# A change to a kernel

A Trainium2 kernel in raw Bass. Each change is traced through the code before it is run; then its result is given, and at the end why.

## The inputs

From the reference program:

~~~python
kernel_name = 'mk_early_fusion_embed_d1_tok_img768_r4_fc3607'
~~~

The reference program's inputs, by name, type and shape:

~~~text
x: float32 [64, 3, 96, 96]
x_txt: int32 [64, 32]
L0_tok_W: float32 [192, 768]
L0_tok_b: float32 [192]
L0_tok_class_token: float32 [1, 192]
L0_tok_pos_embedding: float32 [37, 192]
L0_txt_tune_ids: int32 [256]
L0_txt_base_weight: float32 [50257, 192]
L0_txt_train_weight: float32 [256, 192]
L0_attn_w_qkv: float32 [576, 192]
L0_attn_b_qkv: float32 [576]
L0_attn_w_proj: float32 [192, 192]
L0_attn_b_proj: float32 [192]
L0_ffn_ln1_g: float32 [192]
L0_ffn_ln1_b: float32 [192]
L0_ffn_qkv_w: float32 [576, 192]
L0_ffn_proj_w: float32 [192, 192]
L0_ffn_proj_b: float32 [192]
L0_ffn_ln2_g: float32 [192]
L0_ffn_ln2_b: float32 [192]
L0_ffn_gate_w: float32 [8, 192]
L0_ffn_gate_b: float32 [8]
L0_ffn_w1: float32 [8, 768, 192]
L0_ffn_b1: float32 [8, 768]
L0_ffn_w2: float32 [8, 192, 768]
L0_ffn_b2: float32 [8, 192]
~~~

## The kernel

This version passes the check below. Parts that the changes do not touch are left out, as marked.

~~~python
from contextlib import ExitStack
import concourse.bass as bass
from concourse import mybir
F32 = mybir.dt.float32
F32R = mybir.dt.float32r
BF16 = mybir.dt.bfloat16
I32 = mybir.dt.int32
U32 = mybir.dt.uint32
ALU = mybir.AluOpType
ACT = mybir.ActivationFunctionType
AX_X = mybir.AxisListType.X
P = 128
BATCH, IMG, TXT = 64, 36, 32
SEQ = 1 + IMG + TXT
TOKENS = BATCH * SEQ
TILES = 36
GROUPS = TILES // 4
ROWS = TILES * P
PAD = ROWS - TOKENS
C = 192
# ... lines 21 to 37 left out
QUEUED = 1 + C
def after(eng, sem, count):
    if not isinstance(count, int) or count > 0:
        eng.wait_ge(sem, count)
# ... lines 42 to 53 left out
    def sb(self, name, shape, dt=F32):
        return self.ctx.enter_context(self.nc.sbuf_tensor(self.phase + name, shape, dt))
    def psum(self, name, shape, dt=F32):
        return self.ctx.enter_context(self.nc.psum_tensor(self.phase + name, shape, dt))
    def sem(self, name):
        self.sems.append(self.nc.alloc_semaphore(self.phase + name))
        return self.sems[-1]
RING = 6
ROUNDS = IMG // 2 // RING
def embed(nc, d, rows_d):
    with ExitStack() as ctx:
        m = Memory(nc, ctx, "emb")
        w = m.sb("tok_w", [P, 6, C])
        patch = [m.sb(f"patch{k}", [P, 6, P]) for k in range(RING)]
        place = m.sb("place", [P, IMG // 2, C])
        bias = m.sb("tok_bias", [P, C])
        emb = [m.sb(f"emb{k}", [P, C]) for k in range(RING)]
        cls = m.sb("cls", [BATCH, 2, C])
        zero = m.sb("zero", [P, C])
        ids = m.sb("ids", [P, 16], I32)
        idf = m.sb("idf", [P, 16])
        tune = m.sb("tune", [P, TUNE], I32)
# ... lines 76 to 82 left out
        row = m.sb("row", [P, 16], I32)
        base = m.sb("base", [P, 16, C])
        train = m.sb("train", [P, 16, C])
        acc = [m.psum(f"emb_acc{k}", [P, 512]) for k in range(RING)]
        w_in, place_in, cls_in, ids_in = (m.sem(x) for x in ("w_in", "place_in", "cls_in", "ids_in"))
        patch_in = [m.sem(f"patch_in{k}") for k in range(RING)]
        place_done, cls_done, zero_done = m.sem("place_done"), m.sem("cls_done"), m.sem("zero_done")
        acc_done, emb_done = m.sem("acc_done"), m.sem("emb_done")
        stored = [m.sem(f"stored{k}") for k in range(RING)]
# ... lines 92 to 95 left out
        with nc.Block() as block:
            @block.sync
            def _(sp):
# ... lines 99 to 104 left out
                for half in range(2):
                    sp.dma_start(place[64 * half:64 * half + 64, :, :],
                                 d["pos"][1 + half:1 + half + 35:2, :].partition_broadcast(64)).then_inc(place_in, 16)
                sp.dma_start(bias[:, :], d["tok_b"].partition_broadcast(P)).then_inc(place_in, 16)
                for k in range(2, RING):
# ... lines 110 to 115 left out
                with sp.Fori(0, ROUNDS - 1) as i:
                    for k in range(RING):
                        sp.wait_ge(acc_done, RING * i + 1 + k)
                        load(RING * i + RING + k, k)
                        store(RING * i + k, k, RING * i + 1 + k)
                for t in range(RING * (ROUNDS - 1), RING * ROUNDS):
                    store(t, t % RING, t + 1)
                for k in range(RING):
# ... lines 124 to 155 left out
            def _(pe):
# ... lines 157 to 163 left out
                for k in range(RING):
                    tile(k, 1, 0)
                with pe.Fori(1, ROUNDS) as i:
                    for k in range(RING):
                        tile(k, i + 1, RING * (i - 1) + k + 1)
            @block.vector
            def _(dve):
# ... lines 171 to 187 left out
                dve.tensor_tensor(place[:, :, :], place[:, :, :],
# ... lines 189 to 192 left out
                def tile(t, k, n, stores):
                    dve.wait_ge(acc_done, n)
                    after(dve, stored[k], stores)
                    dve.tensor_tensor(emb[k][:, :], acc[k][:, 0:C],
                                      place[:, bass.ds(t, 1), :].rearrange("p a c -> p (a c)"),
                                      ALU.add).then_inc(emb_done, 1)
                for k in range(RING):
                    tile(k, k, 1 + k, 0)
                with dve.Fori(1, ROUNDS) as i:
                    for k in range(RING):
                        tile(RING * i + k, k, RING * i + 1 + k, 32 * i)
# ... lines 204 to 242 left out
def first_norm(nc, d, rows_d, h, x_all):
    with ExitStack() as ctx:
# ... lines 245 to 250 left out
        rows_in = [m.sem(f"rows_in{g}") for g in range(GROUPS)]
# ... lines 252 to 254 left out
        with nc.Block() as block:
            @block.sync
            def _(sp):
                sp.dma_start(ident[:, :], d["ident"]).then_inc(ident_in, 16)
                for g in range(GROUPS):
                    sp.dma_start(h[:, 4 * g:4 * g + 4, :],
                                 rows_d[512 * g:512 * g + 512, :].rearrange("(t p) c -> p t c", p=P)).then_inc(rows_in[g], 16)
                for g in range(GROUPS):
# ... lines 263 to 265 left out
            def _(dve):
# ... lines 267 to 274 left out
                def group(g):
                    stats(g)
                    apply(g - 1)
                    hold(dve, xn_done, 4 * g, n.turn)
                    norm_inverse(dve, n, g + 1)
                stats(0)
                norm_inverse(dve, n, 1)
                group(1)
                with dve.Fori(2, GROUPS) as g:
                    group(g)
                apply(GROUPS - 1)
            @block.scalar
            def _(act):
                def group(g):
                    norm_root(act, n, g + 1)
                    act.wait_ge(t_done, g + 1)
                    act.activation(x_all[:, 0, bass.ds(512 * g, 512)], ta[:, :], ACT.Copy).then_inc(ta_out, 1)
                    act.activation(x_all[0:CB, 1, bass.ds(512 * g, 512)], tb[0:CB, :], ACT.Copy).then_inc(tb_out, 1)
                group(0)
                with act.Fori(1, GROUPS) as g:
                    group(g)
            @block.tensor
            def _(pe):
                pe.wait_ge(ident_in, 16)
                def group(g):
                    after(pe, ta_out, g)
                    after(pe, tb_out, g)
                    for k in range(4):
                        pe.wait_ge(xn_done, 4 * g + k + 1)
                        pe.transpose(ta[:, P * k:P * k + P], xn[k][:, 0:P], ident[:, :])
                        mm = pe.transpose(tb[0:CB, P * k:P * k + P], xn[k][:, P:C], ident[:, :])
                    mm.then_inc(t_done, 1)
                group(0)
                with pe.Fori(1, GROUPS) as g:
                    group(g)
# ... lines 310 to 318 left out
def attention(nc, d, parts_d, x_all, ot_all, w_name, bias_name, rope):
    with ExitStack() as ctx:
# ... lines 321 to 379 left out
        with nc.Block() as block:
            @block.sync
            def _(sp):
# ... lines 383 to 431 left out
                run(sp.Fori, pair)
            @block.scalar
            def _(act):
# ... lines 435 to 512 left out
                run(act.Fori, pair)
            @block.gpsimd
            def _(pool):
# ... lines 516 to 538 left out
                with pool.Fori(1, CHUNKS // 2) as i:
# ... lines 540 to 542 left out
            def _(dve):
# ... lines 544 to 571 left out
                def negmax(g, place):
                    dve.wait_ge(s_done, g + 1)
                    half, b2 = place % 2, place // 2
# ... lines 575 to 623 left out
                run(dve.Fori, pair)
# ... lines 625 to 627 left out
            def _(pe):
# ... lines 629 to 710 left out
                run(pe.Fori, pair)
# ... lines 712 to 723 left out
def in_pairs(fori, group):
    group(1, 1)
    group(2, 0)
    with fori(2, GROUPS // 2) as i:
        group(2 * i - 1, 1)
        group(2 * i, 0)
    group(GROUPS - 2, 1)
    group(GROUPS - 1, 0)
def between(nc, d, h, ot_all, x_all, kept_d):
    with ExitStack() as ctx:
# ... lines 734 to 748 left out
        with nc.Block() as block:
            @block.sync
            def _(sp):
                sp.dma_start(wp[:, :, :], d["proj1_w"]).then_inc(w_in, 16)
                load_heads(sp, ots, ots_in, acc_done, ot_all, 0)
                sp.dma_start(ident[:, :], d["ident"]).then_inc(const_in, 16)
                for j, name in enumerate(("ln1_g", "ln1_b")):
                    sp.dma_start(gain[:, j:j + 1], d[name][0:P].rearrange("(p a) -> p a", a=1)).then_inc(const_in, 16)
                    sp.dma_start(gain[0:CB, 2 + j:3 + j], d[name][P:C].rearrange("(p a) -> p a", a=1)).then_inc(const_in, 16)
                def group(g, last=False):
                    if not last:
                        load_heads(sp, ots, ots_in, acc_done, ot_all, g + 1)
                    sp.wait_ge(hp_done, 4 * g + 4)
                    sp.dma_start(kept_d[bass.ds(512 * g, 512), :].rearrange("(t p) c -> p t c", p=P), hp[:, :, :]).then_inc(kept, 16)
                with sp.Fori(0, GROUPS - 1) as g:
                    group(g)
                group(GROUPS - 1, True)
                sp.wait_ge(kept, 16 * GROUPS)
            @block.vector
            def _(dve):
                hs = [hp[:, k, :] for k in range(4)]
                def rows_of(g):
                    return [tile_of(h, 4 * g + k) for k in range(4)]
                def add(g):
                    after(dve, kept, 16 * g)
                    after(dve, y_done, 4 * g)
                    for k in range(4):
                        dve.wait_ge(acc_done, 4 * g + k + 1)
                        dve.tensor_tensor(hs[k], acc[k][:, 0:C], rows_of(g)[k], ALU.add).then_inc(hp_done, 1)
                    norm_stats(dve, n1, hs, g + 1, hp_done)
                    norm_inverse(dve, n1, g + 1)
                def second(g):
                    after(dve, t_done, g)
                    norm_apply(dve, n2, [x[:, :] for x in xn], rows_of(g), g + 1, xn_done)
                def first(g):
                    norm_apply(dve, n1, rows_of(g), hs, g + 1, y_done)
                    after(dve, xn_done, 4 * g)
                    norm_stats(dve, n2, rows_of(g), g + 1, y_done)
                    norm_inverse(dve, n2, g + 1)
                def group(g):
                    add(g)
                    second(g - 1)
                    first(g)
                add(0)
                first(0)
                group(1)
                with dve.Fori(2, GROUPS) as g:
                    group(g)
                second(GROUPS - 1)
            @block.scalar
            def _(act):
                act.wait_ge(const_in, 16 * 5)
                def group(g):
                    norm_root(act, n2, g + 1)
                    if not (isinstance(g, int) and g == GROUPS - 1):
                        norm_root(act, n1, g + 2)
                    act.wait_ge(t_done, g + 1)
                    act.activation(x_all[:, 0, bass.ds(512 * g, 512)], ta[:, :], ACT.Identity, scale=gain[:, 0:1], bias=gain[:, 1:2]).then_inc(t_out, 1)
                    act.activation(x_all[0:CB, 1, bass.ds(512 * g, 512)], tb[0:CB, :], ACT.Identity, scale=gain[0:CB, 2:3], bias=gain[0:CB, 3:4]).then_inc(t_out, 1)
                norm_root(act, n1, 1)
                group(0)
                with act.Fori(1, GROUPS - 1) as g:
                    group(g)
                group(GROUPS - 1)
            @block.tensor
            def _(pe):
                pe.wait_ge(w_in, 16)
                def transposes(g):
                    after(pe, t_out, 2 * g)
                    for k in range(4):
                        pe.wait_ge(xn_done, 4 * g + k + 1)
                        pe.transpose(ta[:, P * k:P * k + P], xn[k][:, 0:P], ident[:, :])
                        mm = pe.transpose(tb[0:CB, P * k:P * k + P], xn[k][:, P:C], ident[:, :])
                    mm.then_inc(t_done, 1)
                def group(g):
                    project_heads(pe, ots, ots_in, acc, acc_done, wp, g + 1, hp_done)
                    transposes(g - 1)
                for g in range(2):
                    project_heads(pe, ots, ots_in, acc, acc_done, wp, g, hp_done)
                pe.wait_ge(const_in, 16 * 5)
                group(1)
                with pe.Fori(2, GROUPS - 1) as g:
# ... lines 831 to 836 stand in the diff
        ident = m.sb("ident", [P, P])
        wp = m.sb("wp", [P, 3, C])
        gain = m.sb("gain", [P, 4])
        gate_a = m.sb("gate_a", [P, EXPERTS])
        gate_c = m.sb("gate_c", [CB, EXPERTS])
        gate_b = m.sb("gate_b", [P, EXPERTS])
        trif = m.sb("trif", [P, P])
        tri = m.sb("tri", [P, P], BF16)
        ones = m.sb("ones", [P, P], BF16)
        eight = m.sb("eight", [P, EXPERTS])
        region = m.sb("region", [P, EXPERTS])
        valid = m.sb("valid", [P, TILES])
        dump = m.sb("dump", [P, TILES, 2])
        ots = [m.sb(f"ots{k}", [P, 3, P]) for k in range(4)]
        xp = m.sb("xp", [P, 4, C])
# ... lines 852 to 859 stand in the diff
        lg = m.sb("lg", [P, 4, EXPERTS])
        v8 = m.sb("v8", [P, 4, EXPERTS])
        i8 = m.sb("i8", [P, 4, EXPERTS], U32)
        idf = m.sb("idf", [P, 4, 2])
        mb = m.sb("mb", [P, 4, EXPERTS], BF16)
        seen_f = m.sb("seen_f", [P, EXPERTS])
        seen = m.sb("seen", [P, EXPERTS], BF16)
# ... lines 867 to 873 stand in the diff
        tb = m.psum("tb", [P, 512])
        lg_ps = m.psum("lg_ps", [P, 512])
        rk_ps = m.psum("rk_ps", [P, 512])
        const_in = m.sem("const_in")
        w_in = m.sem("w_in")
        N_CONST = 14
        ots_in = [m.sem(f"ots_in{k}") for k in range(4)]
        (acc_done, z1_done, xp_done, hk_in, sum_done, z_done, t_done, z_out, lg_done, lg_out, top, pick, seen_done,
         rank_done, slot, prep) = (m.sem(x) for x in (
# ... lines 883 to 889 stand in the diff
            def _(sp):
                def const(dst, src):
                    sp.dma_start(dst, src).then_inc(const_in, 16)
                sp.dma_start(wp[:, :, :], d["proj2_w"]).then_inc(w_in, 16)
                load_heads(sp, ots, ots_in, acc_done, ot_all, 0)
                const(ident[:, :], d["ident"])
                const(result_row[:, :, :], d["result_row"])
                for j, name in enumerate(("ln2_g", "ln2_b")):
                    const(gain[:, j:j + 1], d[name][0:P].rearrange("(p a) -> p a", a=1))
                    const(gain[0:CB, 2 + j:3 + j], d[name][P:C].rearrange("(p a) -> p a", a=1))
                const(gate_a[:, :], d["gate_wT"][0:P, :])
                const(gate_c[:, :], d["gate_wT"][P:C, :])
                const(gate_b[:, :], d["gate_b"].partition_broadcast(P))
                const(trif[:, :], d["tri"])
                const(eight[:, :], d["eight"])
                const(region[:, :], d["region"])
                const(valid[:, :], d["valid"])
                const(dump[:, :, :], d["dump"])
                def group(g, last=False):
                    if not last:
                        load_heads(sp, ots, ots_in, acc_done, ot_all, g + 1)
                    after(sp, sum_done, g)
                    sp.dma_start(hk[:, :, :], kept_d[bass.ds(512 * g, 512), :].rearrange("(t p) c -> p t c", p=P)).then_inc(hk_in, 16)
                group(0)
                with sp.Fori(1, GROUPS - 1) as g:
                    group(g)
                group(GROUPS - 1, True)
            @block.gpsimd
            def _(pool):
                pool.memset(ones[:, :], 1.0).then_inc(prep, 1)
                def send(g, k):
                    pool.wait_ge(z1_done, 3 * g + 3)
                    hold(pool, slot, 4 * g + 4, pool_turn)
                    for j in range(8):
                        z = (z0, z1)[j % 2][k]
# ... lines 925 to 933 stand in the diff
                dve.memset(seen[:, :], 0.0).then_inc(prep, 1)
                xs = [xp[:, k, :] for k in range(4)]
                def rows_and_stats(g):
                    rows = [tile_of(h, 4 * g + k) for k in range(4)]
                    after(dve, z_done, 4 * g)
                    after(dve, sum_done, g)
                    for k in range(4):
                        dve.wait_ge(acc_done, 4 * g + k + 1)
                        dve.tensor_tensor(xs[k], acc[k][:, 0:C], rows[k], ALU.add).then_inc(xp_done, 1)
# ... lines 943 to 949 stand in the diff
                    dve.wait_ge(hk_in, 16 * (g + 1))
                    dve.tensor_tensor(h[:, bass.ds(4 * g, 4), :], hk[:, :, :], xp[:, :, :], ALU.add).then_inc(sum_done, 1)
                def choose(g):
                    dve.wait_ge(lg_done, g + 1)
                    dve.tensor_tensor(lg[:, :, :], lg_ps[:, 0:32].rearrange("p (k e) -> p k e", e=EXPERTS),
                                      gate_b[:, :].unsqueeze(1).to_broadcast([P, 4, EXPERTS]), ALU.add).then_inc(lg_out, 1)
                    hold(dve, lg_out, g + 1, n.turn)
                    for k in range(4):
                        dve.max(v8[:, k, :], lg[:, k, :]).then_inc(top, 1)
                    hold(dve, top, 8 * g + 4, n.turn)
                    for k in range(4):
                        dve.max_index(i8[:, k, :], v8[:, k, :], lg[:, k, :]).then_inc(top, 1)
                    dve.tensor_copy(top2[:, bass.ds(4 * g, 4), :], v8[:, :, 0:2]).then_inc(pick, 1)
                    dve.wait_ge(top, 8 * g + 8)
                    dve.tensor_copy(idf[:, :, :], i8[:, :, 0:2]).then_inc(pick, 1)
                    dve.wait_ge(pick, 5 * g + 2)
                    for j in range(2):
                        dve.tensor_tensor(picked[:, :, j, :], eight[:, :].unsqueeze(1).to_broadcast([P, 4, EXPERTS]),
                                          idf[:, :, j:j + 1].to_broadcast([P, 4, EXPERTS]), ALU.is_equal).then_inc(pick, 1)
                    dve.wait_ge(pick, 5 * g + 4)
                    v = valid[:, bass.ds(4 * g, 4)]
                    dve.tensor_tensor(picked[:, :, :, :].rearrange("p t j e -> p t (j e)"), picked[:, :, :, :].rearrange("p t j e -> p t (j e)"),
                                      v.unsqueeze(2).to_broadcast([P, 4, 16]), ALU.mult).then_inc(pick, 1)
                    dve.wait_ge(pick, 5 * g + 5)
                    after(dve, rank_done, g)
                    dve.tensor_tensor(mb[:, :, :], picked[:, :, 0, :], picked[:, :, 1, :], ALU.add).then_inc(seen_done, 1)
                def place(g, k):
                    dve.wait_ge(seen_done, 2 * g + 1)
                    dve.tensor_reduce(group_sum[:, :], mb[:, :, :].rearrange("p k e -> p e k"), AX_X, ALU.add).then_inc(slot, 1)
                    dve.wait_ge(rank_done, g + 1)
                    dve.tensor_tensor(rank[:, :, :], rk_ps[:, 0:32].rearrange("p (k e) -> p k e", e=EXPERTS),
                                      region[:, :].unsqueeze(1).to_broadcast([P, 4, EXPERTS]), ALU.add).then_inc(slot, 1)
                    dve.wait_ge(slot, 4 * g + 2)
                    dve.tensor_tensor(seen_f[:, :], seen_f[:, :], group_sum[:, :], ALU.add).then_inc(lg_out_2, 1)
                    for j in range(2):
                        dve.tensor_tensor(prod[:, :, j, :], picked[:, :, j, :], rank[:, :, :], ALU.mult).then_inc(prod_done, 1)
# ... lines 986 to 992 stand in the diff
                                      dump[:, bass.ds(4 * g, 4), :], ALU.add).then_inc(slot, 1)
                lg_out_2, prod_done = m.sem("seen_sum"), m.sem("prod_done")
                rows_and_stats(0)
                normalized(0, 0)
                dve.wait_ge(const_in, 16 * N_CONST)
                dve.tensor_copy(tri[:, :], trif[:, :]).then_inc(prep, 1)
# ... lines 999 to 1007 stand in the diff
                dve.tensor_copy(counts[:, :], rk_ps[:, 64:64 + EXPERTS]).then_inc(prep, 1)
                dve.wait_ge(prep, 5)
            @block.scalar
            def _(act):
                def group(g, k):
# ... lines 1013 to 1019 stand in the diff
                    after(act, lg_done, g)
                    act.activation(za[:, :], ta[:, :], ACT.Identity, scale=gain[:, 0:1], bias=gain[:, 1:2]).then_inc(z_out, 1)
                    act.activation(zb[:, :], tb[0:CB, :], ACT.Identity, scale=gain[0:CB, 2:3], bias=gain[0:CB, 3:4]).then_inc(z_out, 1)
# ... lines 1023 to 1029 stand in the diff
                def transposes(g, b2):
                    after(pe, z_out, 2 * g)
                    for k in range(4):
                        pe.wait_ge(z_done, 4 * g + k + 1)
                        pe.transpose(ta[:, P * k:P * k + P], z0[b2][:, k, 1:1 + P], ident[:, :])
                        mm = pe.transpose(tb[0:CB, P * k:P * k + P], z0[b2][:, k, 1 + P:QUEUED], ident[:, :])
                    mm.then_inc(t_done, 1)
                def logits(g):
                    pe.wait_ge(z_out, 2 * g + 2)
                    after(pe, lg_out, g)
                    for k in range(4):
                        o = lg_ps[:, EXPERTS * k:EXPERTS * k + EXPERTS]
                        pe.matmul(o, za[:, P * k:P * k + P], gate_a[:, :], start=True, stop=False)
                        mm = pe.matmul(o, zb[:, P * k:P * k + P], gate_c[:, :], start=False, stop=True)
                    mm.then_inc(lg_done, 1)
                def count(g):
                    pe.wait_ge(seen_done, 2 * g + 1)
                    after(pe, slot, 4 * g)
                    for k in range(4):
                        o = rk_ps[:, EXPERTS * k:EXPERTS * k + EXPERTS]
                        pe.matmul(o, tri[:, :], mb[:, k, :], start=True, stop=False)
                        for j in range(k):
                            pe.matmul(o, ones[:, :], mb[:, j, :], start=False, stop=False)
                        mm = pe.matmul(o, ones[:, :], seen[:, :], start=False, stop=True)
                    mm.then_inc(rank_done, 1)
                project_heads(pe, ots, ots_in, acc, acc_done, wp, 0, xp_done)
                project_heads(pe, ots, ots_in, acc, acc_done, wp, 1, xp_done)
                pe.wait_ge(const_in, 16 * N_CONST)
                pe.wait_ge(prep, 4)
                def group(g, k):
# ... lines 1060 to 1072 stand in the diff
                pe.wait_ge(seen_done, 2 * GROUPS)
                pe.wait_ge(slot, 4 * GROUPS)
                pe.matmul(rk_ps[:, 64:64 + EXPERTS], ones[:, :], seen[:, :], start=True, stop=True).then_inc(rank_done, 1)
def plan(nc, d, queue_d, keep, shares, table):
    top2, counts = keep
    with ExitStack() as ctx:
        m = Memory(nc, ctx, "plan")
        eight = m.sb("eight", [P, EXPERTS])
        region = m.sb("region", [P, EXPERTS])
        number = m.sb("number", [P, TUNE])
        cf = m.sb("cf", [P, EXPERTS])
        ci = m.sb("ci", [P, EXPERTS], I32)
        ct = m.sb("ct", [P, EXPERTS], I32)
        tiles = m.sb("tiles", [P, EXPERTS])
        end = [m.sb(f"end{k}", [P, EXPERTS]) for k in range(2)]
        begin = m.sb("begin", [P, EXPERTS])
        fill = m.sb("fill", [P, EXPERTS], I32)
        tn = m.sb("tn", [P, MOE_TILES])
        cmp = m.sb("cmp", [P, MOE_TILES, EXPERTS])
        te = m.sb("te", [P, MOE_TILES])
        hot = m.sb("hot", [P, MOE_TILES, EXPERTS])
        first = m.sb("first", [P, MOE_TILES])
        real = m.sb("real", [P, MOE_TILES])
        local = m.sb("local", [P, MOE_TILES])
        base = m.sb("base", [P, MOE_TILES])
        diff = m.sb("diff", [P, TILES])
        ex = m.sb("ex", [P, TILES])
        den = m.sb("den", [P, TILES])
        filler = m.sb("filler", [P, 4, C])
        filler_row = m.sb("filler_row", [P, EXPERTS + 2, 4])
        surplus_row = m.sb("surplus_row", [P, MOE_TILES])
        const_in, rows_in, step, ex_done, diff_done = (
            m.sem(x) for x in ("const_in", "rows_in", "step", "ex_done", "diff_done"))
        filled = [m.sem(f"filled{k}") for k in range(2)]
        table_done = m.sem("table_done")
        def fill_rows(eng, start, e):
            rows = queue_d[bass.ds(start, SLOTS), :].rearrange("(t p) c -> p t c", p=P)
            eng.dma_start(rows[:, :, 1:QUEUED], filler[:, :, :]).then_inc(filled[e % 2], 16)
            eng.dma_start(rows[:, :, 0:1], filler_row[:, e, :].unsqueeze(2), allow_slow_non_contiguous=True).then_inc(filled[e % 2], 16)
        def fill_queues(eng, k):
            eng.wait_ge(rows_in, 32)
            eng.wait_ge(table_done, 1)
            fill_rows(eng, SURPLUS + SLOTS * k, EXPERTS + k)
            eng.wait_ge(table_done, 2)
            for e in range(k, EXPERTS, 2):
                start = eng.value_load(fill[0:1, e:e + 1], min_val=e * REGION, max_val=e * REGION + TOKENS)
                fill_rows(eng, start, e)
            eng.wait_ge(filled[k], 16 * (EXPERTS + 2))
        with nc.Block() as block:
            @block.sync
            def _(sp):
                sp.dma_start(eight[:, :], d["eight"]).then_inc(const_in, 16)
                sp.dma_start(region[:, :], d["region"]).then_inc(const_in, 16)
                sp.dma_start(number[:, :], d["number"]).then_inc(const_in, 16)
                sp.dma_start(filler_row[:, :, :], d["filler_row"]).then_inc(rows_in, 16)
                sp.dma_start(surplus_row[:, :], d["surplus_row"]).then_inc(rows_in, 16)
                fill_queues(sp, 0)
            @block.scalar
            def _(act):
                act.wait_ge(diff_done, 1)
                act.activation(ex[:, :], diff[:, :], ACT.Exp).then_inc(ex_done, 1)
                fill_queues(act, 1)
            @block.vector
            def _(dve):
                said = [0]
                def then(ins):
                    said[0] += 1
                    ins.then_inc(step, 1)
                    dve.wait_ge(step, said[0])
                dve.tensor_tensor(diff[:, :], top2[:, :, 1], top2[:, :, 0], ALU.subtract).then_inc(diff_done, 1)
                dve.memset(filler[:, :, :], 0.0).then_inc(table_done, 1)
                dve.wait_ge(const_in, 48)
                then(dve.tensor_scalar(ci[:, :], counts[:, :], float(SLOTS - 1), None, ALU.add))
                then(dve.tensor_scalar(ct[:, :], ci[:, :], SLOTS.bit_length() - 1, None, ALU.logical_shift_right))
                then(dve.tensor_copy(tiles[:, :], ct[:, :]))
                dve.tensor_tensor(fill[:, :], counts[:, :], region[:, :], ALU.add).then_inc(table_done, 1)
                src = tiles
                for k, by in enumerate((1, 2, 4)):
                    dst = end[k % 2]
                    then(dve.tensor_copy(dst[:, :], src[:, :]))
# ... lines 1153 to 1179 left out
def experts(nc, d, queue_d, y_d, table):
    with ExitStack() as ctx:
# ... lines 1182 to 1184 left out
        xr = [m.sb(f"xr{k}", [P, 4, QUEUED + CB]) for k in range(2)]
        place = [m.sb(f"place{k}", [P, 4], I32) for k in range(2)]
# ... lines 1187 to 1208 left out
        def run(fori, tile):
            for k in range(2):
                tile(0, k, True)
            with fori(1, MOE_TILES // 2) as i:
# ... lines 1213 to 1215 left out
        with nc.Block() as block:
            @block.sync
            def _(sp):
                sp.dma_start(ident[:, :], d["ident"]).then_inc(const_in, 16)
                def load(i, k, used):
# ... lines 1221 to 1226 left out
                    sp.dma_start(xr[k][:, :, 0:QUEUED], rows).then_inc(x_in[k], 16)
                    sp.dma_start(xr[k][:, :, QUEUED:], rows[:, :, 1 + P:QUEUED]).then_inc(x_in[k], 16)
# ... lines 1229 to 1244 left out
                with sp.Fori(1, MOE_TILES // 2) as i:
# ... lines 1246 to 1249 left out
            def _(pool):
                def tile(i, k, more):
# ... lines 1252 to 1254 left out
                    pool.tensor_copy(place[k][:, :], xr[k][:, :, 0]).then_inc(place_done, 1)
                    pool.wait_ge(place_done, t + 1)
                    for j in range(4):
                        hold(pool, y_done, 4 * t + j + 1, pool_turn)
                        pool.indirect_dma_start(y_d, bass.IndirectOffsetOnAxis(place[k][:, j:j + 1], 0),
                                                y[k][:, j, :], None).then_inc(stored[k], 16)
                run(pool.Fori, tile)
# ... lines 1262 to 1264 left out
            def _(act):
# ... lines 1266 to 1288 left out
                run(act.Fori, tile)
            @block.vector
            def _(dve):
# ... lines 1292 to 1319 left out
                run(dve.Fori, tile)
            @block.tensor
            def _(pe):
                pe.wait_ge(const_in, 16 * 7)
                def transposes(i, k):
                    t = 2 * i + k
                    pe.wait_ge(x_in[k], 32 * (i + 1))
                    after(pe, xf_done, 2 * t)
                    for j in range(4):
                        pe.transpose(ta[:, P * j:P * j + P], xr[k][:, j, 1:1 + P], ident[:, :])
                        mm = pe.transpose(tc[:, P * j:P * j + P], xr[k][:, j, 1 + P:], ident[:, :])
                    mm.then_inc(t_done, 1)
# ... lines 1332 to 1354 left out
                run(pe.Fori, tile)
def combine(nc, h, out_d, y_d, shares):
    with ExitStack() as ctx:
# ... lines 1358 to 1360 left out
        got_in = [m.sem(f"got_in{g}") for g in range(GROUPS)]
# ... lines 1362 to 1370 left out
        with nc.Block() as block:
            @block.sync
            def _(sp):
                for g in range(GROUPS):
# ... lines 1375 to 1377 left out
                for g in range(GROUPS):
# ... lines 1379 to 1381 left out
                sp.wait_ge(stored, 16 * (GROUPS + 1))
            @block.vector
            def _(dve):
                for g in range(GROUPS):
                    dve.wait_ge(got_in[g], 32 if g + 1 < GROUPS else 64)
# ... lines 1387 to 1396 left out
def vit_moe_layer(nc, d, out):
    rows_d = nc.dram_tensor("rows_scratch", [ROWS, C], F32, kind="Internal").ap()
    kept_d = nc.dram_tensor("kept_scratch", [ROWS, C], F32, kind="Internal").ap()
    queue_d = nc.dram_tensor("queue_scratch", [SURPLUS + 2 * SLOTS, QUEUED], F32, kind="Internal").ap()
# ... lines 1401 to 1404 left out
    with ExitStack() as ctx:
# ... lines 1406 to 1420 left out
        table = m.sb("table", [P, 2, MOE_TILES], I32)
# ... lines 1422 to 1487 left out
~~~

## The check

Each version is built for the chip and then run in the instruction-level simulator with its race detector on. The run must end, and the outputs must be finite and agree with the reference within bounds. A version can fail by a data race, a semaphore race, a deadlock, NaN or inf, wrong values, a read of memory that it has not written, or a refusal by the build. The simulator fills memory that was never written with NaN and refuses most reads of bytes that still belong to an earlier tile.

## Change 1, to the kernel above

~~~diff
--- before.py
+++ after.py
@@ -831,6 +831,15 @@
                     group(g)
                 for g in range(GROUPS - 2, GROUPS):
                     transposes(g)
+ROUND = 4
+def in_rings(fori, group):
+    for g in range(1, ROUND):
+        group(g, g)
+    with fori(1, GROUPS // ROUND) as i:
+        for k in range(ROUND):
+            group(ROUND * i + k, k)
+    for g in range(GROUPS // ROUND * ROUND, GROUPS):
+        group(g, g % ROUND)
 def dispatch(nc, d, h, ot_all, kept_d, queue_d, keep):
     with ExitStack() as ctx:
         m = Memory(nc, ctx, "disp")
@@ -852,8 +861,8 @@
         hk = m.sb("hk", [P, 4, C])
         picked = m.sb("picked", [P, 4, 2, EXPERTS])
         sl = m.sb("sl", [P, 4, 2])
-        z0 = [m.sb(f"z0_{k}", [P, 4, QUEUED]) for k in range(2)]
-        z1 = [m.sb(f"z1_{k}", [P, 4, QUEUED]) for k in range(2)]
+        z0 = [m.sb(f"z0_{k}", [P, 4, QUEUED]) for k in range(ROUND)]
+        z1 = [m.sb(f"z1_{k}", [P, 4, QUEUED]) for k in range(ROUND)]
         result_row = m.sb("result_row", [P, TILES, 2])
         za = m.sb("za", [P, 512])
         zb = m.sb("zb", [CB, 512])
@@ -867,7 +876,7 @@
         group_sum = m.sb("group_sum", [P, EXPERTS])
         rank = m.sb("rank", [P, 4, EXPERTS])
         prod = m.sb("prod", [P, 4, 2, EXPERTS])
-        slot_i = [m.sb(f"slot_i{k}", [P, 8], I32) for k in range(2)]
+        slot_i = [m.sb(f"slot_i{k}", [P, 8], I32) for k in range(ROUND)]
         n = NormGroup(m, "n3")
         acc = [m.psum(f"acc{k}", [P, 512]) for k in range(4)]
         ta = m.psum("ta", [P, 512])
@@ -883,7 +892,7 @@
              "acc_done", "z1_done", "xp_done", "hk_in", "sum_done", "z_done", "t_done", "z_out", "lg_done", "lg_out",
              "top", "pick", "seen_done", "rank_done", "slot", "prep"))
         pool_turn = m.sem("pool_turn")
-        sent = [m.sem(f"sent{k}") for k in range(2)]
+        sent = [m.sem(f"sent{k}") for k in range(ROUND)]
         top2, counts = keep
         with nc.Block() as block:
             @block.sync
@@ -925,9 +934,9 @@
                         pool.indirect_dma_start(queue_d, bass.IndirectOffsetOnAxis(slot_i[k][:, j:j + 1], 0),
                                                 z[:, j // 2, :], None).then_inc(sent[k], 16)
                 send(0, 0)
-                in_pairs(pool.Fori, send)
-                pool.wait_ge(sent[0], 128 * (GROUPS // 2 + 1))
-                pool.wait_ge(sent[1], 128 * (GROUPS // 2))
+                in_rings(pool.Fori, send)
+                for k in range(ROUND):
+                    pool.wait_ge(sent[k], 128 * len(range(k, GROUPS, ROUND)))
             @block.vector
             def _(dve):
                 dve.memset(seen_f[:, :], 0.0).then_inc(prep, 1)
@@ -943,7 +952,7 @@
                     norm_stats(dve, n, xs, g + 1, xp_done)
                     norm_inverse(dve, n, g + 1)
                 def normalized(g, k):
-                    after(dve, sent[k], 64 * (g - k))
+                    after(dve, sent[k], 128 // ROUND * (g - k))
                     after(dve, t_done, g - 1)
                     after(dve, z1_done, 3 * (g - 1))
                     norm_apply(dve, n, [z0[k][:, t, 1:QUEUED] for t in range(4)], xs, g + 1, z_done)
@@ -986,7 +995,7 @@
                     dve.wait_ge(prod_done, 2 * g + 2)
                     dve.wait_ge(lg_out_2, g + 1)
                     dve.tensor_copy(seen[:, :], seen_f[:, :]).then_inc(seen_done, 1)
-                    after(dve, sent[k], 64 * (g - k))
+                    after(dve, sent[k], 128 // ROUND * (g - k))
                     dve.tensor_reduce(sl[:, :, :], prod[:, :, :, :], AX_X, ALU.add).then_inc(slot, 1)
                     dve.wait_ge(slot, 4 * g + 3)
                     dve.tensor_tensor(slot_i[k][:, :].rearrange("p (k j) -> p k j", j=2), sl[:, :, :],
@@ -999,9 +1008,9 @@
                 def group(g, k):
                     rows_and_stats(g)
                     choose(g - 1)
-                    place(g - 1, 1 - k)
+                    place(g - 1, (k - 1) % ROUND)
                     normalized(g, k)
-                in_pairs(dve.Fori, group)
+                in_rings(dve.Fori, group)
                 choose(GROUPS - 1)
                 place(GROUPS - 1, 0)
                 dve.wait_ge(rank_done, GROUPS + 1)
@@ -1013,7 +1022,7 @@
                     norm_root(act, n, g + 1)
                     if isinstance(g, int) and g == 0:
                         act.wait_ge(const_in, 16 * N_CONST)
-                    after(act, sent[k], 64 * (g - k))
+                    after(act, sent[k], 128 // ROUND * (g - k))
                     for j, z in enumerate((z0, z1)):
                         act.activation(z[k][:, :, 0], result_row[:, bass.ds(4 * g, 4), j], ACT.Copy).then_inc(z1_done, 1)
                     act.wait_ge(t_done, g + 1)
@@ -1023,7 +1032,7 @@
                     act.wait_ge(z_done, 4 * g + 4)
                     act.activation(z1[k][:, :, 1:QUEUED], z0[k][:, :, 1:QUEUED], ACT.Copy).then_inc(z1_done, 1)
                 group(0, 0)
-                in_pairs(act.Fori, group)
+                in_rings(act.Fori, group)
             @block.tensor
             def _(pe):
                 pe.wait_ge(w_in, 16)
@@ -1060,13 +1069,13 @@
                     def project(*tiles):
                         if not (isinstance(g, int) and g == GROUPS - 1):
                             project_heads(pe, ots, ots_in, acc, acc_done, wp, g + 1, xp_done, tiles)
-                    transposes(g - 1, 1 - k)
+                    transposes(g - 1, (k - 1) % ROUND)
                     project(0)
                     logits(g - 1)
                     project(1)
                     count(g - 1)
                     project(2, 3)
-                in_pairs(pe.Fori, group)
+                in_rings(pe.Fori, group)
                 transposes(GROUPS - 1, 0)
                 logits(GROUPS - 1)
                 count(GROUPS - 1)
~~~

### Trace

1. The diff, hunk by hunk.
   - New `ROUND = 4` and `in_rings`, which drives `group(g, k)` in place of `in_pairs`.
   - `z0`, `z1`, `slot_i`: two buffers each become four.
   - `sent`: two semaphores become four.
   - Pool: `in_rings(pool.Fori, send)` and new final waits, one per `sent[k]`.
   - DVE `normalized`: the threshold becomes `128 // ROUND * (g - k)`.
   - DVE `place`: the same threshold, guarding `slot_i[k]`.
   - DVE `group`: the previous buffer is `(k - 1) % ROUND`, driven by `in_rings`.
   - ACT: the same threshold, driven by `in_rings`.
   - PE: `transposes(g - 1, (k - 1) % ROUND)`, driven by `in_rings`.

2. Coverage of `in_rings`. `TILES = 36`, so `GROUPS = 9` and `GROUPS // ROUND = 2`. The Python part gives (1,1), (2,2), (3,3). `fori(1, 2)` makes one trip, i=1, giving (4,0), (5,1), (6,2), (7,3). The tail is `range(8, 9)`, giving (8, 0). With the separate (0,0) call, every group 0..8 appears once with k = g mod 4. All four engines use the same helper, so they agree on g and k.

3. Previous-buffer index. For (1,1) it is 0, for (4,0) it is (−1)%4 = 3, for (7,3) it is 2, and for (8,0) it is 3, which holds group 7. The trailing calls `place(GROUPS - 1, 0)` and `transposes(GROUPS - 1, 0)` name buffer 0, and 8 mod 4 = 0. The indices close.

4. Thresholds on `sent`. `send` issues eight DMAs with `then_inc(sent[k], 16)`, so 128 per group. `128 // ROUND * (g - k)` parses as 32·(g−k).
   - Groups 1..3: integer 0, and `after` skips it.
   - Group 4, k=0: 128, meaning group 0 sent.
   - Group 7, k=3: 128, meaning group 3 sent.
   - Group 8, k=0: 256, meaning groups 0 and 4 sent.
   
   Each equals every earlier use of that buffer.

5. In `place` the argument is g−1. At (4,0) in the loop it is `place(4i-1, 3)`, with threshold 32·(4i−4), which is 0 at i=1. If this count is an expression, `after` does not skip it and emits a wait for ≥ 0. Could that hang? A counter that only rises from zero meets it at once, and buffer 3 of `slot_i` has no earlier user at group 3. The next, `place(4, 0)`, waits for 128. `place(7, 3)` in the tail is integer 32·4 = 128. `place(8, 0)` waits for 256. A zero wait would be harmless.

6. Final pool waits: `128 * len(range(k, GROUPS, ROUND))`. k=0 has 0, 4, 8, so 384. k=1, 2, 3 have two groups each, so 256. The totals issued are the same, so the waits are met and are exact.

7. Can a `sent` wait be met by a mix of two generations? The Trainium skill's DMA page warns that two DMAs in flight on one semaphore can fill an intermediate count. Take `sent[0]` ≥ 128 for group 4. The increments beyond 128 come from `send(4, 0)`, which first has `pool.wait_ge(z1_done, 15)` and a hold on `slot` ≥ 20. The 15th `z1_done` comes after ACT's own wait on `sent[0]`, and `slot` = 20 comes after DVE's waits in `normalized(4,0)` and `place(4,0)`. So no increment of generation two exists until all three waiters have passed 128. All waits are at whole multiples of 128, with nothing newer in flight.

8. Reuse of `z0[k]` columns 1:193. DVE's `norm_apply` writes them for group g; the last user is g−4. The readers of g−4 are these.
   - The pool DMAs: covered by step 4.
   - PE transposes: `after(dve, t_done, g - 1)` covers groups 0..g−2.
   - The ACT copy to `z1`: `after(dve, z1_done, 3 * (g - 1))` covers groups 0..g−2.
   
   At g=4: `t_done` ≥ 3 and `z1_done` ≥ 9, while group 0 needs only 1 and 3. The margin grew with the ring. Closed.

9. Column 0 and `z1`. ACT writes `z[k][:, :, 0]` and later `z1[k][:, :, 1:QUEUED]`. The only other readers of these bytes are the pool's DMAs, guarded by ACT's `after(act, sent[k], ...)` ahead of the writes. PE reads `1:1 + P` and `1 + P:QUEUED`, which leave column 0 alone. For `send(g, k)`, `z1_done` ≥ 3g+3 orders all three ACT writes, and the last of those follows `z_done` ≥ 4g+4, so DVE's rows are also present. All four buffers are thus written under their own name before their first send; for buffer 3 that is group 3.

10. Did the old, tighter `sent` wait order anything single-buffered? `sl`, `prod`, `picked`, `rank` and `group_sum` have one copy.
    - `sl` of group g is read by the `slot_i` write, which brings `slot` to 4g+4. Group g+1 waits for `slot` ≥ 4(g+1)+2 before going on to its `tensor_reduce` into `sl`.
    - The `prod` writes of g+1 come after that same wait, and that covers the reduce of g.
    - `xp` is guarded by `after(dve, z_done, 4 * g)` and `sum_done`.
    - `rk_ps` and `mb` go by `rank_done` and `slot`.
    
    None needed a `sent` wait, and the pool reads only `slot_i`, `z0` and `z1`, which are all ringed.

11. Reuse of `slot_i[k]`. `place` waits for `sent[k]` before `slot` step three, and the write of `slot_i[k]` follows. The pool reads it after `slot` ≥ 4g+4. Both sides use k = g mod 4. Closed.

12. Deadlock? The order of calls inside each `group` did not move; only the `sent` waits became later-dated. DVE at group 4 needs `send(0,0)`, which needs `z1_done` 3 and `slot` 4. The first comes from ACT `group(0,0)`. The second comes from `place(0, 0)` in DVE `group(1,1)`. Group 8 needs `send(4,0)`, which needs `place(4,0)` from group 5. No cycle.

13. PE projection. In the loop `project` is always on: g = 4..7 projects groups 5..8. The tail g=8 is an integer and skips. Groups 0 and 1 are projected ahead and groups 1..3 project 2..4. Every group 0..8 is projected once, matching the SP loads, which go up to 8. ACT's `g == 0` test still catches only `group(0, 0)`.

14. More transfers in flight: the pool may now have four groups outstanding, 32 indirect DMAs, where it had 16. Do the DRAM writes overlap? Slots come from rank plus region, one per token and expert, and from `dump` for padding. `PAD` = 4608 − 4416 = 192 rows, all in the last two tiles, so all in group 8. The wider window brings no repeated row. The Trainium skill gives too many descriptors for the carveout as a hang cause on the Pool queue but no count that would fix a limit of outstanding DMAs here.

15. Space. Each `z` buffer is 4·193·4 = 3088 bytes per partition, four more give 12352, and `slot_i` adds 64. The printed dispatch buffers come to roughly 45 KiB. `h` is 27 KiB, and the shapes of other outer buffers are left out. Against about 208 KiB usable, the growth looks small. PSUM is untouched. Shapes and dtypes of all operands are as before, so no new engine rule applies. The loop body of `in_rings` makes four calls of `group` where that of `in_pairs` makes two; whether that strains registers is not printed.

16. Weighing. No fault was found. The riskiest new access is DVE's overwrite of `z0[0]` in group 4 while group 0's queue DMAs may still read it, closed by `after(dve, sent[k], 128 // ROUND * (g - k))` = 128. Residual doubts are a possible register-valued wait for zero, descriptor capacity and unseen space. The forecast is a pass.

Verdict before the run: it passes the check (chance of passing: 88 in 100).

### Result

The version passed the check.

## Why change 1 passed

A near version produced NaN or inf:

~~~text
NonfiniteError: rows_scratch has 16896 nan elements, 17.1875%
~~~

From that version to this one (the hunks that bear on the fault; 9 others are left out):

~~~diff
--- before.py
+++ after.py
@@ -832,13 +832,13 @@
                 for g in range(GROUPS - 2, GROUPS):
                     transposes(g)
-RING = 4
+ROUND = 4
 def in_rings(fori, group):
-    for g in range(1, RING):
+    for g in range(1, ROUND):
         group(g, g)
-    with fori(1, GROUPS // RING) as i:
-        for k in range(RING):
-            group(RING * i + k, k)
-    for g in range(GROUPS // RING * RING, GROUPS):
-        group(g, g % RING)
+    with fori(1, GROUPS // ROUND) as i:
+        for k in range(ROUND):
+            group(ROUND * i + k, k)
+    for g in range(GROUPS // ROUND * ROUND, GROUPS):
+        group(g, g % ROUND)
 def dispatch(nc, d, h, ot_all, kept_d, queue_d, keep):
     with ExitStack() as ctx:
~~~

The easiest place to break is the module-level name. `embed` reads `RING` when it is called, so a rebinding lower in the file changes it, while `ROUNDS = IMG // 2 // RING` keeps the value 3 fixed above. `ROUND = 4` leaves `RING = 6`, and `embed` covers 6·3 = 18 image tiles.

In the near version `RING = 4` makes that 4·3 = 12. Tiles 12 to 17 are never stored. By the slices of `d["pos"]`, tile t holds positions 1+2t and 2+2t, so positions 25 to 36 of each 69-row sequence stay unwritten. The message fits the first 512-row read of `rows_d` in `first_norm`: 512·192 = 98304 elements, with seven whole sequences giving 84 rows and the remaining 29 rows giving 4. That is 88 rows, 16896 elements, 17.1875%. The deciding rule is Python's late lookup of globals, seen in the code; the NaN fill is the checker's.

Within `dispatch`, `after(dve, sent[k], 128 // ROUND * (g - k))` and its ACT twin hold each buffer until its earlier sends have landed: 128 at group 4, 256 at group 8.

The trace in hindsight. The forecast was right. Steps 4, 7, 8 and 9 decided it: whole multiples of 128, no newer generation in flight, and every reader of `z0` and `z1` covered. Step 1 lists "New `ROUND = 4`" but nowhere is the new module-level name tested against `RING` and `ROUNDS`, which `embed` reads; that risk went unexamined. Steps 14 and 15 left descriptor capacity, unseen space and registers open on unprinted facts. The pass settles space and registers for the build and the simulator; descriptor capacity on a chip is not run.

To carry over. When a change adds a module-level constant to a kernel file, check whether that name is already bound, which functions read it when called, and which constants were already computed from its old value.
